# A change to a kernel

A Trainium2 kernel in raw Bass. Each change is traced through the code before it is run; then its result is given, and at the end why.

## The inputs

From the reference program:

~~~python
kernel_name = 'mk_vit_tower_postln_d1_tok_img256_r4_62a9c7'
~~~

The reference program's inputs, by name, type and shape:

~~~text
x: float32 [4, 3, 224, 224]
L0_tok_ln1_g: float32 [192]
L0_tok_ln1_b: float32 [192]
L0_tok_W1: float32 [192, 64]
L0_tok_b1: float32 [64]
L0_tok_ln2_g: float32 [64]
L0_tok_ln2_b: float32 [64]
L0_tok_Wp1: float32 [64, 64]
L0_tok_bp1: float32 [64]
L0_tok_lnp_g: float32 [64]
L0_tok_lnp_b: float32 [64]
L0_tok_Wp2: float32 [64, 64]
L0_tok_bp2: float32 [64]
L0_ffn_gate_w: float32 [64, 8]
L0_ffn_gate_b: float32 [8]
L0_ffn_w1: float32 [8, 64, 256]
L0_ffn_b1: float32 [8, 256]
L0_ffn_w2: float32 [8, 256, 64]
L0_ffn_b2: float32 [8, 64]
~~~

## The kernel

This version passes the check below. Parts that the changes do not touch are left out, as marked.

~~~python
from contextlib import ExitStack
import numpy as np
import concourse.bass as bass
from concourse import mybir
F32 = mybir.dt.float32
F16 = mybir.dt.float16
U32 = mybir.dt.uint32
I32 = mybir.dt.int32
ACT = mybir.ActivationFunctionType
ALU = mybir.AluOpType
AX = mybir.AxisListType
B, CH, IMG, PATCH = 4, 3, 224, 8
HP = IMG // PATCH
ROWS = B * HP
W = HP
D = 64
D2 = 2 * D
PD = CH * PATCH * PATCH
HALF = PD // 2
GW = 4
NB = W // GW
BLK = GW * ROWS
T = ROWS * W
COPIES = 3
E = 8
F = 256
FC = F // 128
CAP = -(-5 * COPIES * T // (4 * E))
KT_FULL = W - GW
KT_REST = T - KT_FULL * 128
KT = KT_FULL + 1
SHARE = 128 - ROWS
NPAIR = KT_FULL // 2 + 1
LAST = NPAIR - 1
ROUND_BLOCKS = [range(0, 4)]
DENSE = range(4, NB)
NR = len(ROUND_BLOCKS)
PARTS = [slice(r.start * GW, r.stop * GW) for r in ROUND_BLOCKS]
ENDS = [PARTS[0]] + [slice(j * GW, (j + 1) * GW) for j in DENSE]
FINAL = [1, 0, 2, 3]
DROPPED = [slice(ENDS[1].start, ENDS[2].stop), ENDS[0], ENDS[3]]
RTOK = [len(r) * BLK for r in ROUND_BLOCKS]
RTILES = [(n + E * 127) // 128 for n in RTOK]
RTILE0 = [sum(RTILES[:r]) for r in range(NR)]
NTILE = sum(RTILES)
STRIDE = [-(-n // 128) * 128 for n in RTOK]
RECORD = 66
FILL = 21
FILLS = [-(-(E * STRIDE[r] + 128 * RTILES[r]) // (128 * FILL)) for r in range(NR)]
SROWS = [n * 128 * FILL for n in FILLS]
NOWHERE = 1 << 20
PAIRS = NB * NPAIR
# ... lines 53 to 59 stand in the diff
def tile_pairs():
    pairs = []
    for r in range(NR):
        end = RTILE0[r] + RTILES[r]
        for t in range(RTILE0[r], end, 2):
            pairs.append(range(t, min(t + 2, end)))
    return pairs
TP = tile_pairs()
TURNED = NPAIR - FIRST_TURN
CHUNKS = E * FC
MASK = 2.0 ** 120
SHIFT = LAST_BLOCK - 1
IN_TABLE = "the table's own arithmetic keeps every entry inside its tensor"
EPS = 1e-5
NORM_EPS = 1e-12
BIG = 3.4028234663852886e38
INF_AS = 10000.0
SPLIT = 256.0
WTOP = 8192.0
KEYS = [slice(0, 64), slice(64, 128)]
G8 = [slice(w, min(w + 2 * GW, W)) for w in range(0, W, 2 * GW)]
NG = len(G8)
HALVES = [slice(0, 4 * GW), slice(4 * GW, W)]
TURN = NB * GW + 5
F_BANK = [("S", 0), ("S", 1), ("S", 2), ("S", 3), ("R", 1), ("R", 3), ("R", 0)]
def layout():
    at, n = {}, 0
    for name, width in (("w1p", CH * D2), ("g1", CH), ("bl1", CH), ("b1", 1), ("wp1", D), ("g2", 1), ("bl2", ROWS),
                        ("bp1", D), ("centre", D2), ("ident", 128), ("pair", 2), ("mean", 128), ("diag", W),
                        ("gp", 1), ("bp", 1), ("wp2", D2), ("bp2", D), ("stack", D), ("base", ROWS), ("image", ROWS),
                        ("ramp", E), ("gate_b", E), ("gate_w", E), ("eb1", E * FC), ("ids", PARTS[0].stop), ("offset", NR * E), ("reset", E * GW),
                        ("tiles", max(RTILES)), ("strict", ROWS)):
        at[name] = slice(n, n + width)
        n += width
    return at, n
AT, PACKED = layout()
EARLY = AT["diag"].stop
def pack(v):
    c = np.zeros((128, PACKED), np.float32)
    def put(name, a):
        c[:a.shape[0], AT[name]] = a.reshape(a.shape[0], -1)
    put("ident", np.eye(128))
    put("stack", np.tile(np.eye(D), (2, 1)))
    b, hp = np.divmod(np.arange(ROWS), HP)
    put("base", COPIES * (b[:, None] < b[None, :]) + (b[:, None] == b[None, :]) * (hp[:, None] < hp[None, :]))
    put("image", b[:, None] == b[None, :])
    put("ramp", np.tile(E - np.arange(E), (128, 1)))
    halves = np.kron(np.eye(2), np.ones((D, D)))
    put("centre", np.eye(D2) - halves / D)
    put("pair", halves[:, [0, D]])
    def twice(a):
        return np.concatenate([a, a])
    def patch_rows(a):
        two = np.zeros((2, PATCH * PATCH, CH, 2, a.shape[-1]), np.float32)
        for i in range(2):
            two[i, :, :, i] = a.reshape(PATCH * PATCH, CH, -1)
        return two.reshape(128, CH, 2, -1)
    put("w1p", patch_rows(v["L0_tok_W1"]))
    for name, key in (("g1", "tok_ln1_g"), ("bl1", "tok_ln1_b")):
        put(name, twice(v["L0_" + key].reshape(PATCH * PATCH, CH)))
    which = np.arange(128) // (PATCH * PATCH)
    put("diag", np.concatenate([np.eye(TURN - 1, W), np.ones((1, W))]))
    put("mean", (which[:, None] == which[None, :]) / PD)
    for name, key in (("b1", "tok_b1"), ("g2", "tok_ln2_g"), ("gp", "tok_lnp_g"), ("bp", "tok_lnp_b"), ("wp1", "tok_Wp1")):
        put(name, twice(v["L0_" + key].reshape(D, -1)))
    wp2 = np.zeros((2, D, 2, D), np.float32)
    wp2[0, :, 0] = wp2[1, :, 1] = v["L0_tok_Wp2"]
    put("wp2", wp2.reshape(D2, D2))
    put("bl2", np.tile(v["L0_tok_ln2_b"][:, None], (1, ROWS)))
    for name, key in (("bp1", "tok_bp1"), ("bp2", "tok_bp2"), ("gate_b", "ffn_gate_b")):
        put(name, np.tile(v["L0_" + key], (128, 1)))
    put("gate_w", v["L0_ffn_gate_w"])
    put("eb1", v["L0_ffn_b1"].reshape(E * FC, 128).T)
    r = np.arange(ROWS)[:, None]
    put("ids", np.concatenate([r * (q.stop - q.start) + np.arange(q.stop - q.start) for q in PARTS], 1))
    put("offset", np.tile(np.concatenate([np.arange(E) * n - 1 for n in STRIDE]), (ROWS, 1)))
    put("reset", np.tile(np.arange(GW) > 0, (ROWS, E)))
    put("tiles", np.arange(max(RTILES))[None])
    put("strict", r < r.T)
    return c
def add(n, k):
    return n + k if k else n
def vit_layer(nc, packed, x, w1, w2, b2, out, records, results):
    with ExitStack() as ctx:
# ... lines 144 to 265 left out
        pS = ctx.enter_context(nc.psum_tensor("pS", [128, 4, 512], F32))
# ... lines 267 to 269 left out
        def scores_at(g):
            return pair_banks[g % 3 if g < NEAR else (g - NEAR) % 2]
        def turned_at(n):
            return (pR[:, 2] if n < TURNED else pS[:, 2])[:, 0:128].bitcast(F16)
        def tile_hidden_at(n):
            return pR[:, 1] if n < TURNED - 1 else pS[:, 0]
        def outputs_at(n):
            return pR[:, 2, 128:128 + 2 * D] if n < TURNED - 2 else (pR[:, 1] if n % 2 else pS[:, 1])[:, 0:2 * D]
# ... lines 278 to 343 left out
        s_exp = sem("s_exp")
        s_es = sem("s_es")
# ... lines 346 to 368 left out
        ld_x = [sem(f"ld_x{n}") for n in range(len(TP))]
# ... lines 370 to 415 left out
        def _(sp):
# ... lines 417 to 436 left out
            for n, tiles in enumerate(TP):
# ... lines 438 to 460 left out
        def _(pool):
# ... lines 462 to 546 left out
            def scatter_results(t):
                r = tile_round(t)
                pool.wait_ge(s_ys, next(n for n, tiles in enumerate(TP) if t in tiles) + 1)
# ... lines 550 to 554 left out
            for j in range(last):
# ... lines 556 to 560 left out
                if j == LAST_BLOCK - 2:
                    pool.wait_ge(s_exp, NPAIR * j)
# ... lines 563 to 570 left out
        def _(act):
# ... lines 572 to 633 left out
            def take_values(j):
                act.wait_ge(s_av, NPAIR * (j + 1))
# ... lines 636 to 638 left out
            def exponentials(j):
                for p in range(NPAIR):
                    g = j * NPAIR + p
# ... lines 642 to 645 left out
                    if j == LAST_BLOCK and p >= FIRST_TURN + 2:
                        relus(p - FIRST_TURN - 2)
# ... lines 648 to 656 left out
                    if j > 1 and p == (0 if j == LAST_BLOCK else 2):
# ... lines 658 to 660 left out
                    if j and j < LAST_BLOCK and p == 9:
                        h2_rows(j - 1)
                    if j and p == (LAST - 1 if j == LAST_BLOCK else LAST):
                        copy_columns(j - 1)
                    if j == LAST_BLOCK and p >= FIRST_TURN:
                        take_columns(p - FIRST_TURN)
                        if p == 9:
                            h2_rows(j - 1)
                    if j == LAST_BLOCK and p == 5:
                        take_x16(0)
                    if j == LAST_BLOCK and p == 6:
                        take_hot(0)
            def h2_rows(j):
                act.wait_ge(s_proot, 2 * j + 2)
                for w in range(GW):
                    nc.scalar.activation(h2_all[:, j * GW + w], pt[:, 2, w], ACT.Copy,
                                         scale=ps_small[:, 5, w:w + 1]).then_inc(s_h2, 1)
                act.wait_ge(s_h2, GW * (j + 1))
                blk = slice(j * GW, (j + 1) * GW)
                nc.scalar.activation(halves[:, blk, 0:D], h2_all[:, blk], ACT.Copy, scale=SPLIT).then_inc(s_hi, 1)
            def dropped_rows(j):
                act.wait_ge(s_drop, 3 * j + 3)
                for w in range(GW):
                    nc.scalar.activation(od_all[:, j * GW + w], h2_all[:, j * GW + w], ACT.Copy,
                                         scale=od_small[:, 2, w:w + 1]).then_inc(s_od, 1)
            def copy_columns(j):
                act.wait_ge(s_h2t, j + 1)
                nc.scalar.copy(xcol[:], pM[0:D, 0:BLK]).then_inc(s_xh, 1)
            def gate_exp(j):
                act.wait_ge(s_lm, j + 1)
                nc.scalar.activation(lg[:, 3], lg[:, 2], ACT.Exp).then_inc(s_pe, 1)
            def keep_dropped(n, c):
                q = DROPPED[n]
                act.wait_ge(s_od, q.stop)
                nc.scalar.copy(o_all[:, c, q], od_all[:, q]).then_inc(s_oc, 1)
            def take_columns(n):
                act.wait_ge(s_T, n + 1)
                if n < TURNED and n >= 2:
                    act.wait_ge(s_Y, n - 1)
                if n >= 3:
                    act.wait_ge(s_H, n - 2)
                k = 128 * len(TP[n])
                nc.scalar.copy(xh[:, n % 3, 0:k], turned_at(n)[:, 0:k]).then_inc(s_xt, 1)
            def relus(n):
                tiles = TP[n]
                if tiles[0] == RTILE0[tile_round(tiles[0])]:
                    act.wait_ge(s_tab, tile_round(tiles[0]) + 1)
                _, of = nc.values_load_multi_w_load_instructions(
                    tab_e[0:1, tiles.start:tiles.stop], engines=(mybir.EngineType.Activation,), min_val=0, max_val=E - 1,
                    skip_runtime_bounds_check_because=IN_TABLE)
                act.wait_ge(s_H, n + 1)
                if n >= 3:
                    act.wait_ge(s_Y, n - 2)
                for q, e in enumerate(of):
                    for k in range(FC):
                        o = tile_hidden_at(n)[:, (q * FC + k) * 128:(q * FC + k + 1) * 128]
                        nc.scalar.activation(hm[:, n % 3, q, k], o, ACT.Relu,
                                             bias=eb1s[:].rearrange("p (e k) -> p e k", k=FC)[:, bass.ds(e, 1), k]
                                             ).then_inc(s_relu, 1)
            def take_x16(b):
                act.wait_ge(s_x16, b + 1)
                if b == 2:
                    act.wait_ge(s_dense, CHUNKS // 4)
                nc.scalar.copy(xhl[:, b % 2], pM[:, 0:BLK // 2].bitcast(F16)).then_inc(s_xhl, 1)
            def take_hot(b):
                act.wait_ge(s_turn, b + 1)
                if b == 0:
                    act.wait_ge(s_clear, 1)
                nc.scalar.copy(hot_t[0:E, b % 2], pHot).then_inc(s_hott, 1)
                nc.scalar.activation(hot_s[:, b % 2], pHot, ACT.Copy, scale=wmax[0:E, 7:8]).then_inc(s_hott, 1)
            def keep_chunk(n):
                act.wait_ge(s_chunk, n + 1)
                if n < 2 * NE:
                    act.wait_ge(s_es, PAIRS)
                else:
                    act.wait_ge(s_dense, (n - 2 * NE) // (2 * FC) + 1)
                c = n % CHUNKS
                nc.scalar.activation(chunk_kept(n), chunk_at(n), ACT.Relu,
                                     bias=eb1s[:, c:c + 1]).then_inc(s_kept, 1)
            def keep_expert(i):
                for k in range(FC):
                    keep_chunk(i * FC + k)
            def take_dense(b):
                act.wait_ge(s_dense, CHUNKS // 4 * (b + 1))
                if b == 2:
                    act.wait_ge(s_yb, 1)
                nc.scalar.copy(yacc[:, b % 2], dense_at(b)).then_inc(s_yacc, 1)
            for j in range(NB):
                exponentials(j)
            last = NB - 1
            take_values(last)
# ... lines 752 to 764 stand in the diff
                    dropped_rows(last - 1)
                    take_x16(1)
# ... lines 767 to 773 stand in the diff
                if e == 0:
                    take_dense(0)
                if e == 1:
                    copy_columns(last)
                if e == 2:
                    keep_dropped(0, 0)
                    keep_dropped(0, 1)
                if e == 3:
                    keep_dropped(0, 2)
                if e == 4:
                    gate_exp(last)
                if e == 5:
                    keep_dropped(1, 0)
                if e == 6:
                    take_x16(2)
                if e == 7:
                    take_hot(2)
            for e in range(E):
                keep_expert(2 * E + e)
                if e == 0:
                    take_dense(1)
                if e in (1, 2):
                    keep_dropped(1, e)
                if e == 3:
                    dropped_rows(last)
                if e == 5:
                    for c in range(COPIES):
                        keep_dropped(2, c)
            take_dense(2)
            for i, n in enumerate(FINAL):
                for c in range(COPIES):
                    act.wait_ge(s_out, i * COPIES + c + 1)
                    for b in (2, 3):
                        store(act, n, c, b)
        @block.tensor
        def _(pe):
            MM = pe.matmul
            pe.wait_ge(ld_pack, 16)
            for c in range(CH):
                MM(pR[:, 1, 0:1], w1p[:, c], packed_at("bl1")[:, c:c + 1], start=(c == 0), stop=(c == CH - 1))
            MM(pR[0:ROWS, 2, 0:D], packed_at("bl2", D), packed_at("wp1", D),
               start=True, stop=True).then_inc(s_bias, 1)
            pe.wait_ge(s_gained, 1)
            for c in range(CH):
                i = MM(pR[:, 0, 0:D2], packed_at("mean"), w1g[:, c], start=(c == 0), stop=(c == CH - 1))
            i.then_inc(s_mean, 1)
            pe.wait_ge(s_b1, 1)
            MM(pR[:, 1, 1:2], packed_at("centre"), b1c[:, 0:1], start=True, stop=True).then_inc(s_b1c, 1)
            def pairs_of(g):
                return range((G8[g].stop - G8[g].start) // 2)
            def turn_patches(c, g):
                if c:
                    pe.wait_ge(s_trc, (c - 1) * NG + g + 1)
                pe.wait_ge(s_oa if g < 2 else s_op, 2 * c + g % 2 + 1)
                for q in pairs_of(g):
                    w = G8[g].start + 2 * q
                    i = pe.transpose(pS[:, g, q * ROWS:(q + 1) * ROWS],
                                     ordered[c][:, w:w + 2].rearrange("p w d -> p (w d)"), ident[0:ROWS, 0:ROWS])
                i.then_inc(s_tr, 1)
            def project(c, g):
                pe.wait_ge(s_trc, c * NG + g + 1)
                n = len(pairs_of(g)) * ROWS
                MM(pR[:, g, 0:n], w1c[:, c], xt[:, g, 0:n], start=(c == 0), stop=(c == CH - 1)).then_inc(s_mm, 1)
            def second_product(g):
                pe.wait_ge(s_trc, (CH - 1) * NG + g + 1)
                pe.wait_ge(s_u, 2 * (g + 1))
                for q in pairs_of(g):
                    w = G8[g].start + 2 * q
                    u = ucols[:, w // 2 * ROWS:(w // 2 + 1) * ROWS]
                    MM(pS[0:ROWS, g, q * D2:(q + 1) * D2], u, wp1d[:].rearrange("p h d -> p (h d)"),
                       start=True, stop=True)
                    MM(pDot[:, w:w + 2], u, pairb[:], start=True, stop=True)
                for q in pairs_of(g):
                    w = G8[g].start + 2 * q
                    i = MM(pSum[:, w:w + 2], usq[:, g % 2, q * ROWS:(q + 1) * ROWS], packed_at("pair"),
                           start=True, stop=True)
                i.then_inc(s_ssq, 1)
            def outer_bias(g):
                n = (G8[g].stop - G8[g].start) * D
                MM(pR[0:ROWS, g, 0:n], r2t[:], outer[:, G8[g]].rearrange("p w d -> p (w d)"),
# ... lines 854 to 910 left out
            def scores(g):
                j, p = divmod(g, NPAIR)
                if g >= 3:
                    pe.wait_ge(s_exp, g - 2 if g < NEAR + 2 else g - 1)
# ... lines 915 to 930 left out
            def values(g):
                j, p = divmod(g, NPAIR)
# ... lines 933 to 990 left out
            def pair_experts(n):
                tiles = TP[n]
# ... lines 993 to 998 left out
            def turn_pair(n):
                pe.wait_ge(ld_x[n], 16 * len(TP[n]))
                if n < TURNED:
                    if n:
                        pe.wait_ge(s_xt, n)
                    if n >= 3:
                        pe.wait_ge(s_yv, TP[n - 3].stop)
                elif n > TURNED:
                    pe.wait_ge(s_xt, n)
                for q, t in enumerate(TP[n]):
                    i = pe.transpose(turned_at(n)[:, q * 128:(q + 1) * 128], x16[:, t, 0:128], ident16[:])
                i.then_inc(s_T, 1)
            def hidden_pair(n, of):
                pe.wait_ge(s_xt, n + 1)
                if n:
                    pe.wait_ge(s_relu, FC * TP[n - 1].stop)
# ... lines 1015 to 1022 left out
            def outputs_pair(n, of):
                pe.wait_ge(s_relu, FC * TP[n].stop)
                back = n - 1 if n < TURNED - 2 else n - 2
                if back >= 0:
                    pe.wait_ge(s_yv, TP[back].stop)
# ... lines 1028 to 1059 left out
            def dense_chunk(n):
# ... lines 1061 to 1064 left out
                if n == 1:
                    pe.wait_ge(s_yv, TP[TURNED - 3].stop)
                    pe.wait_ge(s_xt, TURNED)
                elif n == CHUNKS + 2:
                    pe.wait_ge(s_relu, FC * NTILE)
                elif n == CHUNKS + 3:
                    pe.wait_ge(s_xt, len(TP))
# ... lines 1072 to 1080 left out
                               start=False, stop=(w1_of is ew1l))
                i.then_inc(s_chunk, 1)
            def dense_expert(i):
                for k in range(FC):
                    dense_chunk(i * FC + k)
            def dense_outputs(b, m):
                o = dense_at(b)
                if m == 0:
                    if b == 0:
                        pe.wait_ge(s_att, NB)
                        pe.wait_ge(ld_b2e, 16 * E)
                    elif b == 1:
                        pe.wait_ge(s_yv, NTILE)
                    else:
                        pe.wait_ge(s_yacc, 1)
                    for k in range(PIECES):
                        MM(o[0:D], b2e[:, k], hot_s[:, b % 2], start=(k == 0), stop=False)
                first = b * CHUNKS + m * 2 * FC
                pe.wait_ge(s_kept, first + 2 * FC)
                for k in range(FC):
                    for h, r in enumerate(KEYS):
                        i = MM(o[r], ew2[:, FC * (2 * m + h) + k], chunk_kept(first + FC * h + k),
                               start=(m == 0 and k == 0 and h == 1), stop=(m == E // 2 - 1 and k == FC - 1))
                i.then_inc(s_dense, 1)
            def rows_back(b):
                pe.wait_ge(s_yacc, b + 1)
                if b == 0:
                    pe.wait_ge(s_yv, NTILE)
                elif b == 1:
                    pe.wait_ge(s_y, 1)
                else:
                    pe.wait_ge(s_hott, 2 * len(DENSE))
                for w in range(GW):
                    i = MM(pBack[b][:, w], yacc[:, b % 2, w * ROWS:(w + 1) * ROWS], packed_at("stack"), start=True, stop=True)
                i.then_inc(s_yb, 1)
            pe.wait_ge(ld_rest, 16)
            pe.wait_ge(zeroed, 6)
            last = NB - 1
            scores(0)
            scores(1)
            experts = {}
            for g in range(PAIRS):
                j, p = divmod(g, NPAIR)
                n = p - FIRST_TURN if j == last else -1
                if n == 0:
                    pe.wait_ge(ld_w2, 16)
                    pe.wait_ge(ld_b2p, 16 * PIECES)
                    pe.wait_ge(s_wscale, 1)
                    pe.wait_ge(s_whigh, 4)
                    pe.wait_ge(s_wlow, 4)
                    pe.wait_ge(s_id16, 1)
                if n >= 0:
                    turn_pair(n)
                if n >= 2:
                    outputs_pair(n - 2, experts.pop(n - 2))
                if g + 2 < NEAR + 2:
                    scores(g + 2)
                elif NEAR < g < PAIRS - 1:
                    scores(g + 1)
                if n >= 0:
                    experts[n] = pair_experts(n)
                if n >= 1:
                    hidden_pair(n - 1, experts[n - 1])
                if j == last and p == 4:
                    turn_columns(0)
                if j == last and p == 6:
                    turn_choices(0)
                if j and p == (2 if j == last else 1):
                    post_sums(j - 1)
                if 1 < j < last and p == 3:
                    positions(j - 2, True)
                    if j - 2 == ROUND_BLOCKS[0][-1]:
                        round_counts(0)
                if j and p == (10 if j == last else 9):
                    post_cols(j - 1)
                if j == last and p == LAST:
                    post_gate(j - 1)
                values(g)
                if 0 < j < last and p == LAST:
                    post_gate(j - 1)
# ... lines 1161 to 1170 stand in the diff
            for n in range(TURNED, len(TP)):
                hidden_pair(n, experts[n])
                if n == TURNED + 1:
# ... lines 1174 to 1181 stand in the diff
                if n + 2 < len(TP):
# ... lines 1183 to 1189 stand in the diff
                dense_expert(E + e)
                if e == 0:
                    post_cols(last)
                if e == 2:
                    post_gate(last)
                if e == 1:
                    rows_back(0)
                if e == 4:
                    queue_bases()
                if e == 5:
                    turn_columns(2)
                if e == 7:
                    turn_choices(2)
                if e % 2 and e > 1:
                    dense_outputs(1, (e - 3) // 2)
            dense_outputs(1, E // 2 - 1)
            for e in range(E):
                dense_expert(2 * E + e)
                if e == 2:
                    rows_back(1)
                if e % 2 and e > 1:
                    dense_outputs(2, (e - 3) // 2)
            dense_outputs(2, E // 2 - 1)
            rows_back(2)
        @block.vector
        def _(dve):
            V_ = nc.vector
            class Steps:
                def __init__(self, s, base=0):
                    self.s, self.base, self.n = s, base, 0
                def __call__(self, ins):
                    self.n += 1
                    ins.then_inc(self.s, 1)
                    dve.wait_ge(self.s, add(self.base, self.n))
            step = Steps(dv)
            def bc(ap, n=D):
                return ap.unsqueeze(ap.ndim).broadcast_to([*ap.shape, n])
            def rows(v, n):
                return v.unsqueeze(1).broadcast_to([ROWS, n, v.shape[-1]])
            def inverse_root(x, y, t):
                step(V_.tensor_scalar(t.bitcast(I32), x.bitcast(I32), 1, None, ALU.logical_shift_right))
                step(V_.tensor_scalar(y.bitcast(I32), t.bitcast(I32), -1.0, float(0x5F3759DF), ALU.mult, ALU.add))
                for _ in range(3):
                    step(V_.scalar_tensor_tensor(t, y, -0.5, y, ALU.mult, ALU.mult))
                    step(V_.tensor_tensor(t, t, x, ALU.mult))
                    step(V_.scalar_tensor_tensor(y, t, 1.5, y, ALU.add, ALU.mult))
            dve.wait_ge(ld_pack, 16)
            step(V_.tensor_tensor(w1g[:], w1p, bc(packed_at("g1"), D2), ALU.mult))
            blocks = w1g[:].rearrange("p c (h d) -> p (c h) d", h=2)
            step(V_.tensor_reduce(cen[:, 0:6], blocks, AX.X, ALU.add))
            step(V_.scalar_tensor_tensor(blocks, bc(cen[:, 0:6]), -1.0 / D, blocks, ALU.mult, ALU.add))
            dve.sem_inc(s_gained, 1)
            step(V_.tensor_scalar(wp1g[:], packed_at("wp1"), packed_at("g2"), None, ALU.mult))
            step(V_.tensor_reduce(cen[:, 6:7], wp1g[:], AX.X, ALU.add))
            step(V_.tensor_scalar(cen[:, 7:8], cen[:, 6:7], 1.0 / D, None, ALU.mult))
            dve.wait_ge(s_bias, 1)
            step(V_.tensor_tensor(b1c[:, 0:1], pR[:, 1, 0:1], packed_at("b1"), ALU.add))
            dve.sem_inc(s_b1, 1)
            dve.wait_ge(s_mean, 1)
            step(V_.tensor_tensor(w1c[:], w1g[:], pR[:, 0, 0:D2].unsqueeze(1).broadcast_to([128, CH, D2]), ALU.subtract))
            dve.sem_inc(s_wts, 1)
            dve.wait_ge(zeroed, 3)
            for half in KEYS:
                step(V_.tensor_scalar(wp1d[half, half.start // D], wp1g[half], cen[half, 7:8], None, ALU.subtract))
            dve.sem_inc(s_wp1, 1)
            dve.wait_ge(s_b1c, 1)
            step(V_.tensor_copy(b1c[:, 1:2], pR[:, 1, 1:2]))
            col = b1c[0:D, 1:2]
            step(V_.tensor_copy(b_wide[:], col.broadcast_to([D, 32])))
            step(V_.tensor_tensor(b_sq[:], col.broadcast_to([D, ROWS]), col.broadcast_to([D, ROWS]), ALU.mult))
            step(V_.tensor_tensor(bias2[:], pR[0:ROWS, 2, 0:D], packed_at("bp1", ROWS), ALU.add))
            dve.sem_inc(s_bcol, 1)
            step(V_.tensor_scalar(pairb[:], packed_at("pair"), b1c[:, 1:2], None, ALU.mult))
            step(V_.tensor_reduce(cen2[:, 0:1], bias2[:], AX.X, ALU.add))
            step(V_.tensor_scalar(cen2[:, 1:2], cen2[:, 0:1], 1.0 / D, None, ALU.mult))
            step(V_.tensor_scalar(bias2[:], bias2[:], cen2[:, 1:2], None, ALU.subtract))
            dve.wait_ge(s_ew, 1)
            step(V_.tensor_copy(b_w[0:32], pR[0:32, 2, D:2 * D]))
            step(V_.tensor_copy(b_w[32:33], bias2[32:33]))
            step(V_.tensor_scalar(e_col[:], pR[0:ROWS, 3, 0:1], 1.0 / D, EPS, ALU.mult, ALU.add))
# ... lines 1270 to 1512 left out
            def sums(j):
                total = esum[:, j % 2]
                for p in range(NPAIR):
                    g = j * NPAIR + p
# ... lines 1517 to 1529 left out
                    if j == LAST_BLOCK and p >= FIRST_TURN + 2:
                        take_pair(p - FIRST_TURN - 2)
# ... lines 1532 to 1540 left out
                    if j == LAST_BLOCK and p == 1:
# ... lines 1542 to 1545 left out
                    if j == LAST_BLOCK - 1 and p == 9:
                        tile_table(0)
                    if 1 < j < LAST_BLOCK and p == 4:
# ... lines 1549 to 1552 left out
                    if 1 < j < LAST_BLOCK and p == 7:
# ... lines 1554 to 1556 left out
                dve.wait_ge(s_es, j * NPAIR + NPAIR)
# ... lines 1558 to 1560 left out
            def take_pair(n):
                dve.wait_ge(s_Y, n + 1)
                if n < TURNED - 2:
# ... lines 1564 to 1566 left out
                for q, t in enumerate(TP[n]):
                    V_.tensor_scalar(raw[:, q], outputs_at(n)[:, q * D:(q + 1) * D], xtile[:, t, D + 1:D + 2], None,
                                    ALU.mult).then_inc(s_yv, 1)
                dve.wait_ge(s_yv, TP[n].stop)
                k = len(TP[n])
                to = xtile[:, TP[n].start:TP[n].stop, 0:D]
# ... lines 1573 to 1645 left out
            take_pair(TURNED - 2)
# ... lines 1647 to 1649 left out
            for n in range(TURNED, len(TP)):
                take_pair(n - 1)
                if n == TURNED:
# ... lines 1653 to 1655 left out
                if n == TURNED + 1:
                    post_weight(last - 1)
                    last_dropped()
            take_pair(len(TP) - 1)
# ... lines 1660 to 1713 left out
~~~

## The check

Each version is built for the chip and then run in the instruction-level simulator with its race detector on. The run must end, and the outputs must be finite and agree with the reference within bounds. A version can fail by a data race, a semaphore race, a deadlock, NaN or inf, wrong values, a read of memory that it has not written, or a refusal by the build. The simulator fills memory that was never written with NaN and refuses most reads of bytes that still belong to an earlier tile.

## Change 1, to the kernel above

~~~diff
--- before.py
+++ after.py
@@ -53,7 +53,7 @@
 PIECES = 3
 BF16 = mybir.dt.bfloat16
 LAST_BLOCK = NB - 1
-FIRST_TURN = 7
+FIRST_TURN = 9
 NEAR = NPAIR * LAST_BLOCK + FIRST_TURN - 1
 def tile_round(t):
     return max(r for r in range(NR) if t >= RTILE0[r])
@@ -752,13 +752,12 @@
             relus(TURNED - 2)
             keep_expert(0)
             take_columns(TURNED)
-            keep_expert(1)
             relus(TURNED - 1)
             take_columns(TURNED + 1)
             gate_exp(last - 1)
             for n in range(TURNED, len(TP)):
                 relus(n)
-                keep_expert(n - TURNED + 2)
+                keep_expert(n - TURNED + 1)
                 if n + 2 < len(TP):
                     take_columns(n + 2)
                 if n == TURNED + 1:
@@ -767,7 +766,7 @@
                 if n == TURNED + 3:
                     take_hot(1)
                     h2_rows(last)
-            for i in range(len(TP) - TURNED + 2, E):
+            for i in range(len(TP) - TURNED + 1, E):
                 keep_expert(i)
             for e in range(E):
                 keep_expert(E + e)
@@ -1161,10 +1160,8 @@
             turn_pair(TURNED)
             experts[TURNED] = pair_experts(TURNED)
             dense_expert(0)
-            dense_expert(1)
             hidden_pair(TURNED - 1, experts[TURNED - 1])
             outputs_pair(TURNED - 2, experts.pop(TURNED - 2))
-            dense_outputs(0, 0)
             turn_pair(TURNED + 1)
             experts[TURNED + 1] = pair_experts(TURNED + 1)
             post_sums(last)
@@ -1174,8 +1171,8 @@
                     turn_columns(1)
                 if n == TURNED + 3:
                     turn_choices(1)
-                i = n - TURNED + 2
-                if i % 2 == 0 and i > 2:
+                i = n - TURNED + 1
+                if i % 2 == 0:
                     dense_outputs(0, i // 2 - 1)
                 dense_expert(i)
                 outputs_pair(n - 1, experts.pop(n - 1))
@@ -1183,7 +1180,7 @@
                     turn_pair(n + 2)
                     experts[n + 2] = pair_experts(n + 2)
             outputs_pair(len(TP) - 1, experts.pop(len(TP) - 1))
-            for i in range(len(TP) - TURNED + 2, E):
+            for i in range(len(TP) - TURNED + 1, E):
                 dense_expert(i)
             dense_outputs(0, E // 2 - 1)
             for e in range(E):
~~~

### Trace

1. The diff, in order.
   - `FIRST_TURN` goes from 7 to 9. This moves `NEAR` and `TURNED`, and with them `scores_at`, `turned_at`, `tile_hidden_at`, `outputs_at`, the waits in `scores`, `turn_pair`, `take_columns`, `outputs_pair` and `dense_chunk`, and the block-6 branches on all three engines.
   - Scalar tail: `keep_expert(1)` before the loop goes, the loop keeps expert `n - TURNED + 1`, and the remainder range starts at `len(TP) - TURNED + 1`.
   - PE tail: `dense_expert(1)` and `dense_outputs(0, 0)` go from before the loop, the index becomes `n - TURNED + 1`, the condition becomes `i % 2 == 0`, and the remainder range shifts.
   - Semaphores touched include `s_exp`, `s_T`, `s_xt`, `s_H`, `s_relu`, `s_Y`, `s_yv`, `s_chunk`, `s_kept` and `s_dense`. The PSUM tensors are `pR`, `pS` and whatever `pair_banks` names.

2. Constants. `NB` = 7, `NPAIR` = 24 // 2 + 1 = 13, `LAST_BLOCK` = 6 and `PAIRS` = 91. `RTOK` = 4 × 448 = 1792. `RTILES` = (1792 + 1016) // 128 = 21, so `TP` has 11 entries, ten of two tiles and one of one. `TURNED` goes from 6 to 4. `NEAR` goes from 78 + 6 = 84 to 78 + 8 = 86.

3. Expert coverage in the tail. Is each expert of block 0 still made exactly once? The PE makes expert 0 before the loop. For n = 4..10 it makes i = 1..7, and `range(11 - 4 + 1, 8)` = `range(8, 8)` is empty. Scalar keeps 0, then 1..7, then nothing. Both sequences are 0..7, so the `s_chunk` and `s_kept` totals agree.

4. `dense_outputs(0, m)`. At i = 2, 4, 6 it gives m = 0, 1, 2, and after the loop m = 3. For m = 0 the wait is `s_kept` ≥ 4, chunks 0..3, which are experts 0 and 1. The PE issued expert 1 at n = 4, and scalar keeps it after `relus(4)`, whose `hidden_pair(4)` the PE issued earlier in that trip. For m = 1 the wait is 8, experts 0..3, and expert 3 was issued at n = 6, before the n = 7 trip. For m = 3 the wait is 16, after expert 7. No cycle appears here.

5. Pair coverage in block 6. `n = p - 9` runs 0..3 for p = 9..12. The PE turns 0..3 there, then 4, 5, then `n + 2` for n = 4..8, giving 6..10. Outputs are 0 and 1 at p = 11 and 12, then 2, then 3..9 in the loop, then 10. Scalar `relus` runs 0, 1 inside the block, then 2, 3, then 4..10. DVE takes 0, 1, then 2, then 3..9, then 10. All counts match.

6. The nested `if p == 9: h2_rows(j - 1)` sits under `p >= FIRST_TURN`. Does it still run? At p = 9 the test is 9 >= 9, so it does. `take_x16(0)` at p = 5 and `take_hot(0)` at p = 6 do not depend on the constant.

7. `turn_pair(3)` at p = 12 waits `s_yv` ≥ `TP[0].stop` = 2. `outputs_pair(0)` is issued at p = 11 and `take_pair(0)` is DVE's p = 11 step, so the wait can be met. `dense_chunk(1)` waits `s_yv` ≥ `TP[1].stop` = 4 and `s_xt` ≥ 4. Pair 1 is output at p = 12, and `take_columns(3)` is at p = 12. These are met too.

8. The scores schedule. `if g + 2 < NEAR + 2` issues `scores(g + 2)` for g up to 85, so scores reach 87. At g = 86 nothing is issued. `elif NEAR < g < PAIRS - 1` issues 88, 89, 90 at g = 87, 88, 89. Every g is made once.

9. Which bank does each take? `pair_banks[g % 3 if g < NEAR else (g - NEAR) % 2]`:
   - With `NEAR` = 84: 81→0, 82→1, 83→2, 84→0, 85→1, 86→0, 87→1. Because 84 is a multiple of 3, 84 and 85 keep the slots that modulo 3 would give.
   - With `NEAR` = 86: 81→0, 82→1, 83→2, 84→0, 85→1, 86→0, 87→1, 88→0. Here 86 % 3 = 2, yet g = 86 takes slot 0, last used by g = 84, only two scores back. Likewise 87 takes slot 1 from 85.

10. Is the wait strong enough? `pe.wait_ge(s_exp, g - 2 if g < NEAR + 2 else g - 1)`. Reusing a slot three back needs exponential g - 3 done, which is a count of g - 2. Reusing a slot two back needs exponential g - 2 done, a count of g - 1. In the old version, g = 84 and 85 waited 82 and 83, covering slots held by 81 and 82, and 86 waited 85, covering 84. In the new version g = 86 is below 88 and waits `s_exp` ≥ 84, which covers exponentials 0..83. Slot 0 holds scores 84, whose exponential brings the count to 85. g = 87 waits 85 where 86 is needed.

11. Does another PE wait order it? `scores(86)` is issued in the g = 84 trip (p = 6), with n = -3, so no turn or outputs step precedes it. It comes before `values(84)`. The previous `values(83)` consumes exponential 83, and nothing in its role needs exponential 84. `turn_columns(0)` of p = 4 belongs to `x16`, and `turn_choices(0)` comes after the scores call in the p = 6 trip. Lines 915 to 930 inside `scores` are left out. The printed wait is the one whose count tracks slot reuse, and it falls one short.

12. As the machine runs it: after `s_exp` reaches 84, scalar goes to exponential 84 and reads slot 0, while the PE, released by that same count, writes scores 86 into slot 0. The Trainium skill's PSUM page says that two engines on one bank and quadrant at once raise a collision, and that reads may return wrong data. The skill also says engines run in parallel unless a semaphore orders them. Nothing printed orders exponential 84 before the write.

13. Weighing. The tail rearrangement of experts closes by counts. The fault is the move of `NEAR` to a value that is not a multiple of 3, leaving the `s_exp` wait one short at g = 86 and again at g = 87. Overwritten scores would also give wrong values, but the unordered PE write against the scalar read comes first. The forecast is a data race on the slot of scores 84.

Verdict before the run: it fails with a data race (chance of passing: 4 in 100).

### Result

The version failed with a data race.

~~~text
PsumBankConflict: PSUM bank conflict (core 0): Activation READ(pS) and the earlier PE WRITE(pS) both use PSUM bank 0, partitions 0-31, and nothing orders them: the earlier instruction is PE instruction #1113 and engine Activation is only synchronized with PE instructions through #1098.
Prior Instruction I-3265 :  PE Matmult out=[dt.float32@pS_set:[[2048, 64], [1, 448]]] in=[dt.float16@QL_set+2688:[[3136, 128], [1, 448]], dt.float16@KHL_set+2048:[[3200, 128], [1, 64]]] start_tensor_calc=False stop_tensor_calc=True tile_size=(128, 64) tile_position=(0, 0) 
Current Instruction I-1161 : ACT Activation wait:S[s_es]>=81 out=[dt.float32@ex_set:[[3584, 128], [1, 896]]] in=[dt.float32@pS_set:[[2048, 128], [512, 2], [1, 448]], 0, 0.0000152587890625, 0] func=ActivationFunctionType.Exp  update:S[s_exp]++1
~~~

## Trying a fix

Step 10 found this. The message's PE WRITE(pS) to bank 0, instruction #1113, is a score write released by `s_exp` one count early. ACT's Exp read is ordered only through PE #1098. The two-slot rotation starts at `NEAR`, and since 86 is not a multiple of 3, scores 86 and 87 already take slots used two back, so here the stronger wait should start there too.

~~~diff
--- before.py
+++ after.py
@@ -911,5 +911,5 @@
                 j, p = divmod(g, NPAIR)
                 if g >= 3:
-                    pe.wait_ge(s_exp, g - 2 if g < NEAR + 2 else g - 1)
+                    pe.wait_ge(s_exp, g - 2 if g < NEAR else g - 1)
                 if j == 0:
                     pe.wait_ge(s_khl, 4 + 2 * (1 + (2 * p + 1) // GW) if p < LAST else 4)
~~~

Scores 86 and 87 now wait for 85 and 86, after exponentials 84 and 85 have read the slots being reused. Both exponentials have their scores issued earlier, and `turn_choices(0)` precedes scores 87, so no printed cycle appears. Slot parity at 90 stays as before, which the tail banks likely need. The remaining risk is a second bank conflict or a wait in left-out lines around the shortened tail. Chance of passing: 77 in 100.

The patched version passed the check.

The run confirms that the longer waits at g = 86 and 87 suffice in the simulator, and that no second fault showed; the patched version was not run on a chip. The patch cures the fault and keeps the whole change. It gives up the overlap of scores 86 and 87 with exponentials 84 and 85. `scores_at` is another place, but keeping modulo 3 through 87 would put score 87 in slot 0, which score 88 takes as the code stands, so the later slots would have to shift as well. The forecast's word on the tail banks guessed at left-out lines.

## Why change 1 failed

The rule is the code's own slot reuse: a score may overwrite a slot only after the exponential that read it, three back under modulo 3, two back inside the modulo 2 run, and at the switch whichever earlier score held the slot. Before the change, `NEAR` = 84 was a multiple of 3, so the slots of scores 84 and 85 had still been used three back, and `NEAR + 2` was the right switch. A chip could be harmed: the Trainium skill's PSUM page reports `PSUM_COLLISION` and wrong reads when such accesses overlap in time.

The trace in hindsight. Steps 9 and 10 decided it, and they hold. Step 11 left lines 915 to 930 open, and the contents of `pair_banks` were not printed; the message shows that the shared slot lies in `pS` and that no left-out line supplied the order. The expert tail of steps 3 and 4 and the pair schedule of steps 5 to 7 stand unchanged in the patched version. The trace named g = 87 as a second short wait; the same patched line now makes it wait for 86.

To carry over. When a constant marks where a rotation changes from three slots to two, recompute for the first scores past it which earlier one held the slot and whether the printed wait covers its reader; here 84 keeps the modulo 3 phase and 86 breaks it.
